# A change to a kernel

A Trainium2 kernel in raw Bass. Each change is traced through the code before it is run; then its result is given, and at the end why.

## The inputs

From the reference program:

~~~python
kernel_name = 'mk_cond_resid_d1_seqx_r2_cf21ce'
_drawn_inputs = setup_inputs
def setup_inputs(seed: int=0):
    np.random.seed(seed)
    _w = jnp.asarray
    def _rec_inputs():
        import jax
        import jax.numpy as jnp
        _rk = jax.random.key(seed)
        x = -0.0003929 + 0.9999 * jax.random.normal(jax.random.fold_in(_rk, 1), (32, 512, 512), jnp.float32)
        _lenS = 512 - jax.random.randint(jax.random.fold_in(_rk, 7), (32,), 0, max(1, 512 // 4) + 1, jnp.int32)
        _lenS2 = 512 - jax.random.randint(jax.random.fold_in(_rk, 8), (32,), 0, max(1, 512 // 4) + 1, jnp.int32)
        fside_Bx1x1024x16_0 = 0.00222621 + 0.99962 * jax.random.normal(jax.random.fold_in(_rk, 11), (32, 1, 512, 16), jnp.float32)
        cond_1024 = -0.00745576 + 0.997402 * jax.random.normal(jax.random.fold_in(_rk, 12), (32, 512), jnp.float32)
        return (x, fside_Bx1x1024x16_0, cond_1024)
    x, fside_Bx1x1024x16_0, cond_1024 = _rec_inputs()
    def _L0_cond_setup():
        import jax, jax.numpy as jnp
        import numpy as np
        B, F_, IN, OUT, R = (32, 256, 512, 512, 16)
        key = jax.random.key(seed)
        ks = jax.random.split(key, 6)
        x = jax.random.normal(ks[0], (B, F_, IN), dtype=jnp.float32)
        u = jax.random.normal(ks[1], (B, 1, OUT, R), dtype=jnp.float32)
        v = jax.random.normal(ks[2], (B, 1, IN, R), dtype=jnp.float32)
        b = jax.random.normal(ks[3], (B, 1, OUT), dtype=jnp.float32)
        lim = 1.0 / np.sqrt(IN)
        W = jax.random.uniform(ks[4], (OUT, IN), minval=-lim, maxval=lim, dtype=jnp.float32)
        fc_bias = jax.random.uniform(ks[5], (OUT,), minval=-lim, maxval=lim, dtype=jnp.float32)
        return {'x': x, 'u': u, 'v': v, 'b': b, 'W': W, 'fc_bias': fc_bias}
    _L0_cond_all = _L0_cond_setup()
    _L0_cond_in = {k: v for k, v in _L0_cond_all.items() if k in ('W', 'fc_bias')}
    del _L0_cond_all
    return {'x': x, 'fside_Bx1x1024x16_0': fside_Bx1x1024x16_0, 'cond_1024': cond_1024, 'L0_cond_W': _L0_cond_in['W'], 'L0_cond_fc_bias': _L0_cond_in['fc_bias']}
def setup_inputs(seed=0):
    import zlib
    import numpy as np
    out = dict(_drawn_inputs(seed))
    spreads = {}
    factors = {'fside_Bx1x1024x16_0': 8.0, 'L0_cond_fc_bias': 3.98}
    for name, (base, spread) in spreads.items():
        noise = np.random.default_rng([zlib.crc32(name.encode()), seed]).standard_normal(out[name].shape)
        drawn = base * np.exp(spread * noise) if base else spread * noise
        out[name] = jnp.asarray(drawn.astype(out[name].dtype))
    for name, factor in factors.items():
        out[name] = (out[name] * factor).astype(out[name].dtype)
    return out
~~~

## The kernel

This version passes the check below.

~~~python
from contextlib import ExitStack
import concourse.bass as bass
from concourse import mybir
P = 128
UNROLL = 4
def cond_residual_kernel(nc, x_t, w_t, factors, cond, fc_bias, out_t):
    fp32 = mybir.dt.float32
    fp32r = mybir.dt.float32r
    ALU = mybir.AluOpType
    ACT = mybir.ActivationFunctionType
    BATCHES, FEATURES, ROWS = x_t.shape
    CHUNKS = FEATURES // P
    GROUPS = BATCHES // UNROLL
    RANK = factors.shape[0] // UNROLL
    UPDATE_SCALE = 1.0 / (FEATURES * RANK)
    X_SLOTS = UNROLL
    SLOTS = 2
    STACK = 4
    TILES = P // (STACK * RANK)
    STACK_DMAS = 5 * TILES
    HALF = CHUNKS // 2
    PIECEWISE = 2
    WARM_UPS = 5
    ctx = ExitStack()
    with ctx:
        def sb(name, shape, dt):
            return ctx.enter_context(nc.sbuf_tensor(name, shape, dt))
        def ps(name, shape, dt):
            return ctx.enter_context(nc.psum_tensor(name, shape, dt))
        def sem(name):
            return ctx.enter_context(nc.semaphore(name))
        base_w = sb("base_w", [P, CHUNKS, FEATURES], fp32)
        full_w = sb("full_w", [P, CHUNKS, FEATURES], fp32)
        w_high = [sb(f"w_high{s}", [P, CHUNKS, FEATURES], fp32r) for s in range(SLOTS)]
        w_low = [sb(f"w_low{s}", [P, CHUNKS, FEATURES], fp32r) for s in range(SLOTS)]
        x_in = [sb(f"x_in{s}", [P, CHUNKS, ROWS], fp32) for s in range(X_SLOTS)]
        x_high = [sb(f"x_high{s}", [P, CHUNKS, ROWS], fp32r) for s in range(SLOTS)]
        x_low = [sb(f"x_low{s}", [P, CHUNKS, ROWS], fp32r) for s in range(SLOTS)]
        result = [sb(f"result{s}", [P, CHUNKS, ROWS], fp32) for s in range(SLOTS)]
        f_first = sb("f_first", [P, FEATURES], fp32)
        f_parts = sb("f_parts", [UNROLL * RANK, GROUPS, 3, FEATURES], fp32)
        f_stack = [sb(f"f_stack{s}", [P, 2, FEATURES], fp32r) for s in range(SLOTS)]
        cond_sb = sb("cond_sb", [P, BATCHES, CHUNKS], fp32)
        fc_sb = sb("fc_sb", [P, CHUNKS], fp32)
        bias = sb("bias", [P, BATCHES * CHUNKS], fp32)
        idle = sb("idle", [P, ROWS], mybir.dt.bfloat16)
        idle_gelu = sb("idle_gelu", [P, 1], fp32)
        update = ps("update", [P, CHUNKS, FEATURES], fp32)
        y = [ps(f"y{m}", [P, ROWS], fp32) for m in range(CHUNKS)]
        f_first_loaded = sem("f_first_loaded")
        f_loaded = [sem("f_loaded_group0"), sem("f_loaded_rest")]
        bias_loaded = sem("bias_loaded")
        w_loaded = [sem(f"w_loaded{c}") for c in range(CHUNKS)]
        x_first_loaded = [sem(f"x_first_loaded{c}") for c in range(CHUNKS)]
        x_loaded = [sem(f"x_loaded{s}") for s in range(X_SLOTS)]
        f_high_ready = sem("f_high_ready")
        f_low_ready = sem("f_low_ready")
        stacked = [sem(f"stacked{s}") for s in range(SLOTS)]
        bias_ready = sem("bias_ready")
        idle_zeroed = sem("idle_zeroed")
        f_first_zeroed = sem("f_first_zeroed")
        update_ready = sem("update_ready")
        full_w_ready = sem("full_w_ready")
        w_high_ready = sem("w_high_ready")
        w_low_ready = sem("w_low_ready")
        x_high_ready = sem("x_high_ready")
        x_low_ready = sem("x_low_ready")
        y_ready = sem("y_ready")
        gelu_ready = sem("gelu_ready")
        result_ready = sem("result_ready")
        stored = [sem(f"stored{s}") for s in range(SLOTS)]
        def made(b):
            if isinstance(b, int) and b < PIECEWISE:
                return CHUNKS * (b + 1)
            return CHUNKS * PIECEWISE + b - (PIECEWISE - 1)
        def piecewise(t, j):
            return isinstance(t, int) and UNROLL * t + j < PIECEWISE
        def batch_chunks(dram, b, chunks):
            return dram[bass.ds(b, 1)].rearrange("a (p c) f -> p (a c) f", c=CHUNKS)[:, chunks, :]
        def groups(engine, step):
            for j in range(UNROLL):
                step(0, j)
            with engine.Fori(1, GROUPS - 1) as t:
                for j in range(UNROLL):
                    step(t, j)
            for j in range(UNROLL):
                step(GROUPS - 1, j)
        def is_first(t, j):
            return isinstance(t, int) and t == 0 and j == 0
        def is_last(t, j):
            return isinstance(t, int) and t == GROUPS - 1 and j == UNROLL - 1
        def next_batch(t, j):
            return t + (j + 1) // UNROLL, (j + 1) % UNROLL
        block = ctx.enter_context(nc.Block())
        @block.sync
        def _(sp):
            def load_x(t, j):
                sp.dma_start(x_in[j][:, :, :],
                             batch_chunks(x_t, UNROLL * t + j, slice(0, CHUNKS))).then_inc(x_loaded[j], 16)
            def stack_factors(t, j):
                parts = f_parts[j * RANK:(j + 1) * RANK, bass.ds(t, 1), :, :].rearrange("r a h i -> r (a h) i")
                slot = j % SLOTS
                high, low = parts[:, 0:1, :], parts[:, 1:2, :]
                for copy in range(TILES):
                    row = copy * STACK * RANK
                    for g, sides, pair in ((0, slice(0, 2), high.to_broadcast([RANK, 2, FEATURES])),
                                           (1, slice(0, 2), parts[:, 0:2, :]),
                                           (2, slice(0, 1), low), (2, slice(1, 2), high),
                                           (3, slice(0, 2), low.to_broadcast([RANK, 2, FEATURES]))):
                        sp.dma_start(f_stack[slot][row + g * RANK:row + (g + 1) * RANK, sides, :].bitcast(fp32),
                                     pair).then_inc(stacked[slot], 16)
            for c in range(CHUNKS):
                sp.dma_start(base_w[:, c, :], w_t[:, c, :]).then_inc(w_loaded[c], 16)
                if c == 0:
                    sp.wait_ge(f_first_zeroed, 1)
                    sp.dma_start(f_first[0:RANK, :], factors[0:RANK, 0, :]).then_inc(f_first_loaded, 16)
                if c == 1:
                    sp.dma_start(f_parts[:, 0, 2, :], factors[:, 0, :]).then_inc(f_loaded[0], 16)
                sp.dma_start(x_in[0][:, c, :],
                             x_t[0].rearrange("(p c) f -> p c f", c=CHUNKS)[:, c, :]).then_inc(x_first_loaded[c], 16)
            load_x(0, 1)
            sp.dma_start(cond_sb[:, :, :], cond).then_inc(bias_loaded, 16)
            sp.dma_start(fc_sb[:, :], fc_bias).then_inc(bias_loaded, 16)
            sp.wait_ge(f_low_ready, 1)
            stack_factors(0, 1)
            stack_factors(0, 2)
            sp.dma_start(f_parts[:, 1:GROUPS, 2, :], factors[:, 1:GROUPS, :]).then_inc(f_loaded[1], 16)
            for j in range(2, X_SLOTS):
                load_x(0, j)
            def step(t, j):
                b = UNROLL * t + j
                last_group = isinstance(t, int) and t == GROUPS - 1
                if not (last_group and j >= UNROLL - 3):
                    t3, j3 = t + (j + 3) // UNROLL, (j + 3) % UNROLL
                    sp.wait_ge(update_ready, made(b + 1))
                    stack_factors(t3, j3)
                parts = [slice(0, HALF), slice(HALF, CHUNKS)]
                if is_last(t, j):
                    parts[1:] = [slice(m, m + 1) for m in range(HALF, CHUNKS)]
                for n, part in enumerate(parts):
                    sp.wait_ge(result_ready, 2 * b + n + 1)
                    sp.dma_start(batch_chunks(out_t, b, part),
                                 result[j % SLOTS][:, part, :]).then_inc(stored[j % SLOTS], 16)
                if j == 0 and not last_group:
                    sp.wait_ge(f_low_ready, t + 2)
                if not last_group:
                    load_x(t + 1, j)
            groups(sp, step)
            sp.wait_ge(stored[0], 2 * 16 * BATCHES // SLOTS)
            sp.wait_ge(stored[1], 2 * 16 * BATCHES // SLOTS + 16 * (HALF - 1))
        @block.scalar
        def _(act):
            def split_factors(t):
                act.wait_ge(f_loaded[0 if isinstance(t, int) and t == 0 else 1], 16)
                nc.scalar.activation(f_parts[:, bass.ds(t, 1), 0, :].bitcast(fp32r),
                                     f_parts[:, bass.ds(t, 1), 2, :], ACT.Copy).then_inc(f_high_ready, 1)
            def split_x(t, j):
                act.wait_ge(x_loaded[j], 16 * (t + 1) if j else 16 * t)
                b = UNROLL * t + j
                if not (isinstance(t, int) and b < SLOTS):
                    act.wait_ge(y_ready, CHUNKS * (b - 1))
                nc.scalar.activation(x_high[j % SLOTS][:, :, :], x_in[j][:, :, :],
                                     ACT.Copy).then_inc(x_high_ready, 1)
            def split_w(t, j):
                act.wait_ge(full_w_ready, made(UNROLL * t + j))
                nc.scalar.activation(w_high[j % SLOTS][:, :, :], full_w[:, :, :],
                                     ACT.Copy).then_inc(w_high_ready, 1)
            def high_pieces(b, c):
                if b == 0:
                    act.wait_ge(x_first_loaded[c], 16)
                else:
                    act.wait_ge(x_loaded[b], 16)
                nc.scalar.activation(x_high[b][:, c, :], x_in[b][:, c, :], ACT.Copy).then_inc(x_high_ready, 1)
                act.wait_ge(full_w_ready, CHUNKS * b + c + 1)
                nc.scalar.activation(w_high[b][:, c, :], full_w[:, c, :], ACT.Copy).then_inc(w_high_ready, 1)
            act.wait_ge(idle_zeroed, 1)
            nc.scalar.activation(idle_gelu[:, :], idle[:, 0:1], ACT.Gelu)
            for c in range(CHUNKS):
                high_pieces(0, c)
                if c == 0:
                    split_factors(0)
            def step(t, j):
                b = UNROLL * t + j
                last_group = isinstance(t, int) and t == GROUPS - 1
                tn, jn = next_batch(t, j)
                if piecewise(tn, jn):
                    for c in range(CHUNKS // 2):
                        high_pieces(b + 1, c)
                elif not is_last(t, j):
                    split_x(tn, jn)
                    if piecewise(t, j):
                        split_w(tn, jn)
                for m in range(CHUNKS):
                    act.wait_ge(y_ready, CHUNKS * b + m + 1)
                    if m == 0 and not (isinstance(t, int) and b < SLOTS):
                        act.wait_ge(stored[j % SLOTS], 2 * 16 * (UNROLL // SLOTS * t + j // SLOTS))
                    if m == 0 and is_first(t, j):
                        act.wait_ge(bias_ready, 1)
                    nc.scalar.activation(result[j % SLOTS][:, m, :], y[m][:, :], ACT.Gelu,
                                         bias=bias[:, bass.ds(b * CHUNKS + m, 1)]).then_inc(gelu_ready, 1)
                    if m == 0 and not is_last(t, j) and not piecewise(t, j):
                        split_w(tn, jn)
                if piecewise(tn, jn):
                    for c in range(CHUNKS // 2, CHUNKS):
                        high_pieces(b + 1, c)
                if j == 0 and not last_group:
                    split_factors(t + 1)
            groups(act, step)
        @block.vector
        def _(dve):
            def low_part(out, whole, high, ready):
                nc.vector.tensor_tensor(out, whole, high.bitcast(fp32), ALU.subtract).then_inc(ready, 1)
            def full_weights(chunks):
                nc.vector.scalar_tensor_tensor(full_w[:, chunks, :], update[:, chunks, :], UPDATE_SCALE,
                                               base_w[:, chunks, :], ALU.mult, ALU.add).then_inc(full_w_ready, 1)
            def low_factors(t):
                dve.wait_ge(f_high_ready, t + 1)
                low_part(f_parts[:, bass.ds(t, 1), 1, :].bitcast(fp32r), f_parts[:, bass.ds(t, 1), 2, :],
                         f_parts[:, bass.ds(t, 1), 0, :], f_low_ready)
            def pieces(b, c):
                n, one = CHUNKS * b + c + 1, slice(c, c + 1)
                dve.wait_ge(update_ready, n)
                if b == 0:
                    dve.wait_ge(w_loaded[c], 16)
                else:
                    dve.wait_ge(w_high_ready, n - CHUNKS)
                    dve.wait_ge(w_low_ready, n - CHUNKS)
                full_weights(one)
                dve.wait_ge(x_high_ready, n)
                low_part(x_low[b][:, one, :], x_in[b][:, one, :], x_high[b][:, one, :], x_low_ready)
                dve.wait_ge(w_high_ready, n)
                low_part(w_low[b][:, one, :], full_w[:, one, :], w_high[b][:, one, :], w_low_ready)
            nc.vector.memset(f_first[:, :], 0.0).then_inc(f_first_zeroed, 1)
            for c in range(CHUNKS):
                pieces(0, c)
                if c == 0:
                    low_factors(0)
            dve.wait_ge(bias_loaded, 2 * 16)
            nc.vector.tensor_tensor(bias[:, :].rearrange("p (b m) -> p b m", m=CHUNKS), cond_sb[:, :, :],
                                    fc_sb[:, :].rearrange("p (a m) -> p a m", a=1)
                                    .to_broadcast([P, BATCHES, CHUNKS]), ALU.add).then_inc(bias_ready, 1)
            def add_x(t, j, chunks):
                dve.wait_ge(gelu_ready, CHUNKS * (UNROLL * t + j) + chunks.stop)
                part = result[j % SLOTS][:, chunks, :]
                nc.vector.tensor_tensor(part, part, x_in[j][:, chunks, :], ALU.add).then_inc(result_ready, 1)
            def finish_previous(t, j):
                if not is_first(t, j):
                    tp, jp = (t, j - 1) if j else (t - 1, UNROLL - 1)
                    add_x(tp, jp, slice(HALF, CHUNKS))
                if j == 1 and not (isinstance(t, int) and t == GROUPS - 1):
                    low_factors(t + 1)
            def step(t, j):
                b = UNROLL * t + j
                tn, jn = next_batch(t, j)
                slot = jn % SLOTS
                if piecewise(tn, jn):
                    for c in range(CHUNKS):
                        pieces(b + 1, c)
                elif not is_last(t, j):
                    dve.wait_ge(update_ready, made(b + 1))
                    dve.wait_ge(w_high_ready, made(b))
                    dve.wait_ge(w_low_ready, made(b))
                    full_weights(slice(0, CHUNKS))
                if not piecewise(t, j):
                    finish_previous(t, j)
                if not is_last(t, j) and not piecewise(tn, jn):
                    dve.wait_ge(x_high_ready, made(b + 1))
                    low_part(x_low[slot][:, :, :], x_in[jn][:, :, :], x_high[slot][:, :, :], x_low_ready)
                    dve.wait_ge(w_high_ready, made(b + 1))
                    low_part(w_low[slot][:, :, :], full_w[:, :, :], w_high[slot][:, :, :], w_low_ready)
                if piecewise(t, j):
                    finish_previous(t, j)
                add_x(t, j, slice(0, HALF))
            groups(dve, step)
            for m in range(HALF, CHUNKS):
                add_x(GROUPS - 1, UNROLL - 1, slice(m, m + 1))
        @block.gpsimd
        def _(pool):
            nc.gpsimd.memset(idle[:, :], 0.0).then_inc(idle_zeroed, 1)
        @block.tensor
        def _(pe):
            def high_high(slot, m, c):
                nc.tensor.matmul(y[m][:, :], w_high[slot][:, c, m * P:(m + 1) * P], x_high[slot][:, c, :],
                                 start=(c == 0), stop=False)
            def high_low(slot, m, c):
                nc.tensor.matmul(y[m][:, :], w_high[slot][:, c, m * P:(m + 1) * P], x_low[slot][:, c, :],
                                 start=False, stop=False)
            def low_high(slot, m, c):
                mm = nc.tensor.matmul(y[m][:, :], w_low[slot][:, c, m * P:(m + 1) * P], x_high[slot][:, c, :],
                                      start=False, stop=(c == CHUNKS - 1))
                if c == CHUNKS - 1:
                    mm.then_inc(y_ready, 1)
            def piece(b, c):
                n = CHUNKS * b + c + 1
                if c == CHUNKS - 1:
                    pe.wait_ge(x_low_ready, n)
                    pe.wait_ge(w_low_ready, n)
                    for m in range(CHUNKS):
                        high_high(b, m, c)
                        high_low(b, m, c)
                        low_high(b, m, c)
                    return
                pe.wait_ge(x_high_ready, n)
                pe.wait_ge(w_high_ready, n)
                for m in range(CHUNKS):
                    if b > 0 and c == 0:
                        pe.wait_ge(gelu_ready, CHUNKS * (b - 1) + m + 1)
                    high_high(b, m, c)
                pe.wait_ge(x_low_ready, n)
                for m in range(CHUNKS):
                    high_low(b, m, c)
                pe.wait_ge(w_low_ready, n)
                for m in range(CHUNKS):
                    low_high(b, m, c)
            def first_update(c):
                nc.tensor.matmul(update[:, c, :], f_first[:, c * P:(c + 1) * P], f_first[:, :],
                                 start=True, stop=True).then_inc(update_ready, 1)
            def rank_update(t, j):
                slot = j % SLOTS
                b = UNROLL * t + j
                uses = UNROLL // SLOTS * t + (j // SLOTS + 1 if slot else j // SLOTS)
                pe.wait_ge(stacked[slot], 16 * STACK_DMAS * uses)
                pe.wait_ge(full_w_ready, made(b - 1))
                for c in range(CHUNKS):
                    tile = slice(c % TILES * STACK * RANK, (c % TILES + 1) * STACK * RANK)
                    mm = nc.tensor.matmul(update[:, c, :], f_stack[slot][tile, 0, c * P:(c + 1) * P],
                                          f_stack[slot][tile, 1, :], start=True, stop=True)
                    if piecewise(t, j) or c == CHUNKS - 1:
                        mm.then_inc(update_ready, 1)
            pe.wait_ge(idle_zeroed, 1)
            for _ in range(WARM_UPS):
                nc.tensor.matmul(y[0][:, :], idle[:, 0:P], idle[:, :], start=True, stop=True)
            pe.wait_ge(f_first_loaded, 16)
            for c in range(CHUNKS - 1):
                first_update(c)
            for c in range(CHUNKS):
                if c == 1:
                    first_update(CHUNKS - 1)
                if c == CHUNKS // 2:
                    rank_update(0, 1)
                piece(0, c)
            def step(t, j):
                b = UNROLL * t + j
                slot = j % SLOTS
                if is_first(t, j):
                    return
                if piecewise(t, j):
                    for c in range(CHUNKS):
                        if c == CHUNKS // 2:
                            rank_update(*next_batch(t, j))
                        piece(b, c)
                    return
                if not is_last(t, j):
                    rank_update(*next_batch(t, j))
                pe.wait_ge(w_high_ready, made(b))
                pe.wait_ge(x_low_ready, made(b))
                for m in range(CHUNKS):
                    pe.wait_ge(gelu_ready, CHUNKS * (b - 1) + m + 1)
                    for c in range(CHUNKS):
                        high_high(slot, m, c)
                        high_low(slot, m, c)
                    if m == 0:
                        pe.wait_ge(w_low_ready, made(b))
                    for c in range(CHUNKS):
                        low_high(slot, m, c)
            groups(pe, step)
def kernel(x, fside_Bx1x1024x16_0, cond_1024, L0_cond_W, L0_cond_fc_bias):
    import numpy as np
    import concourse.bacc as bacc
    from concourse import mybir as _mybir
    from concourse.bass_utils import run_bass_kernel_spmd
    x = np.asarray(x)
    batches, rows, features = x.shape
    chunks = features // P
    rank = fside_Bx1x1024x16_0.shape[-1]
    x_t = np.ascontiguousarray(x.transpose(0, 2, 1))
    w_t = np.ascontiguousarray(np.asarray(L0_cond_W).reshape(P, chunks, P, chunks).transpose(2, 3, 1, 0)
                               .reshape(P, chunks, features))
    factors = np.asarray(fside_Bx1x1024x16_0).reshape(batches // UNROLL, UNROLL, P, chunks, rank)
    factors = np.ascontiguousarray(factors.transpose(1, 4, 0, 3, 2).reshape(UNROLL * rank, batches // UNROLL, features))
    cond = np.ascontiguousarray(np.asarray(cond_1024).reshape(batches, P, chunks).transpose(1, 0, 2))
    fc_bias = np.ascontiguousarray(np.asarray(L0_cond_fc_bias).reshape(P, chunks))
    nc = bacc.Bacc("TRN2", target_bir_lowering=False, num_devices=1)
    arrays = {"x_t": x_t, "w_t": w_t, "factors": factors, "cond": cond, "fc_bias": fc_bias}
    args = [nc.dram_tensor(name, a.shape, _mybir.dt.from_np(a.dtype), kind="ExternalInput").ap()
            for name, a in arrays.items()]
    out_t = nc.dram_tensor("out_t", x_t.shape, _mybir.dt.float32, kind="ExternalOutput").ap()
    cond_residual_kernel(nc, *args, out_t)
    got = run_bass_kernel_spmd(nc, [arrays], core_ids=[0])
    return np.ascontiguousarray(got.results[0]["out_t"].transpose(0, 2, 1))
~~~

## The check

Each version is built for the chip and then run in the instruction-level simulator with its race detector on. The run must end, and the outputs must be finite and agree with the reference within bounds. A version can fail by a data race, a semaphore race, a deadlock, NaN or inf, wrong values, a read of memory that it has not written, or a refusal by the build. The simulator fills memory that was never written with NaN and refuses most reads of bytes that still belong to an earlier tile.

## Change 1, to the kernel above

~~~diff
--- before.py
+++ after.py
@@ -15,12 +15,13 @@
     UPDATE_SCALE = 1.0 / (FEATURES * RANK)
     X_SLOTS = UNROLL
     SLOTS = 2
-    STACK = 4
-    TILES = P // (STACK * RANK)
+    TILES = 2
+    TILE = P // TILES
     STACK_DMAS = 5 * TILES
     HALF = CHUNKS // 2
     PIECEWISE = 2
     WARM_UPS = 5
+    PHASES = ((0, 1), (2, 3), (1, 0), (3, 2))
     ctx = ExitStack()
     with ctx:
         def sb(name, shape, dt):
@@ -37,7 +38,7 @@
         x_high = [sb(f"x_high{s}", [P, CHUNKS, ROWS], fp32r) for s in range(SLOTS)]
         x_low = [sb(f"x_low{s}", [P, CHUNKS, ROWS], fp32r) for s in range(SLOTS)]
         result = [sb(f"result{s}", [P, CHUNKS, ROWS], fp32) for s in range(SLOTS)]
-        f_first = sb("f_first", [P, FEATURES], fp32)
+        f_first = sb("f_first", [RANK, FEATURES], fp32)
         f_parts = sb("f_parts", [UNROLL * RANK, GROUPS, 3, FEATURES], fp32)
         f_stack = [sb(f"f_stack{s}", [P, 2, FEATURES], fp32r) for s in range(SLOTS)]
         cond_sb = sb("cond_sb", [P, BATCHES, CHUNKS], fp32)
@@ -58,13 +59,13 @@
         stacked = [sem(f"stacked{s}") for s in range(SLOTS)]
         bias_ready = sem("bias_ready")
         idle_zeroed = sem("idle_zeroed")
-        f_first_zeroed = sem("f_first_zeroed")
         update_ready = sem("update_ready")
         full_w_ready = sem("full_w_ready")
         w_high_ready = sem("w_high_ready")
         w_low_ready = sem("w_low_ready")
         x_high_ready = sem("x_high_ready")
         x_low_ready = sem("x_low_ready")
+        half_summed = sem("half_summed")
         y_ready = sem("y_ready")
         gelu_ready = sem("gelu_ready")
         result_ready = sem("result_ready")
@@ -89,6 +90,10 @@
             return isinstance(t, int) and t == 0 and j == 0
         def is_last(t, j):
             return isinstance(t, int) and t == GROUPS - 1 and j == UNROLL - 1
+        def is_whole(t, j):
+            return piecewise(t, j) or is_last(t, j)
+        def half_rows(half):
+            return slice(half * TILE, (half + 1) * TILE)
         def next_batch(t, j):
             return t + (j + 1) // UNROLL, (j + 1) % UNROLL
         block = ctx.enter_context(nc.Block())
@@ -102,22 +107,16 @@
                 slot = j % SLOTS
                 high, low = parts[:, 0:1, :], parts[:, 1:2, :]
                 for copy in range(TILES):
-                    row = copy * STACK * RANK
+                    row = copy * TILE
                     for g, sides, pair in ((0, slice(0, 2), high.to_broadcast([RANK, 2, FEATURES])),
                                            (1, slice(0, 2), parts[:, 0:2, :]),
                                            (2, slice(0, 1), low), (2, slice(1, 2), high),
                                            (3, slice(0, 2), low.to_broadcast([RANK, 2, FEATURES]))):
                         sp.dma_start(f_stack[slot][row + g * RANK:row + (g + 1) * RANK, sides, :].bitcast(fp32),
                                      pair).then_inc(stacked[slot], 16)
+            sp.dma_start(f_first[:, :], factors[0:RANK, 0, :]).then_inc(f_first_loaded, 16)
             for c in range(CHUNKS):
                 sp.dma_start(base_w[:, c, :], w_t[:, c, :]).then_inc(w_loaded[c], 16)
-                if c == 0:
-                    sp.wait_ge(f_first_zeroed, 1)
-                    sp.dma_start(f_first[0:RANK, :], factors[0:RANK, 0, :]).then_inc(f_first_loaded, 16)
-                if c == 1:
-                    sp.dma_start(f_parts[:, 0, 2, :], factors[:, 0, :]).then_inc(f_loaded[0], 16)
-                sp.dma_start(x_in[0][:, c, :],
-                             x_t[0].rearrange("(p c) f -> p c f", c=CHUNKS)[:, c, :]).then_inc(x_first_loaded[c], 16)
             load_x(0, 1)
             sp.dma_start(cond_sb[:, :, :], cond).then_inc(bias_loaded, 16)
             sp.dma_start(fc_sb[:, :], fc_bias).then_inc(bias_loaded, 16)
@@ -173,6 +172,11 @@
                 nc.scalar.activation(x_high[b][:, c, :], x_in[b][:, c, :], ACT.Copy).then_inc(x_high_ready, 1)
                 act.wait_ge(full_w_ready, CHUNKS * b + c + 1)
                 nc.scalar.activation(w_high[b][:, c, :], full_w[:, c, :], ACT.Copy).then_inc(w_high_ready, 1)
+            for c in range(CHUNKS):
+                act.dma_start(x_in[0][:, c, :],
+                              x_t[0].rearrange("(p c) f -> p c f", c=CHUNKS)[:, c, :]).then_inc(x_first_loaded[c], 16)
+                if c == 0:
+                    act.dma_start(f_parts[:, 0, 2, :], factors[:, 0, :]).then_inc(f_loaded[0], 16)
             act.wait_ge(idle_zeroed, 1)
             nc.scalar.activation(idle_gelu[:, :], idle[:, 0:1], ACT.Gelu)
             for c in range(CHUNKS):
@@ -191,7 +195,7 @@
                     if piecewise(t, j):
                         split_w(tn, jn)
                 for m in range(CHUNKS):
-                    act.wait_ge(y_ready, CHUNKS * b + m + 1)
+                    act.wait_ge(y_ready, CHUNKS * b + (m if is_whole(t, j) else m // TILES * TILES + 1) + 1)
                     if m == 0 and not (isinstance(t, int) and b < SLOTS):
                         act.wait_ge(stored[j % SLOTS], 2 * 16 * (UNROLL // SLOTS * t + j // SLOTS))
                     if m == 0 and is_first(t, j):
@@ -230,7 +234,6 @@
                 low_part(x_low[b][:, one, :], x_in[b][:, one, :], x_high[b][:, one, :], x_low_ready)
                 dve.wait_ge(w_high_ready, n)
                 low_part(w_low[b][:, one, :], full_w[:, one, :], w_high[b][:, one, :], w_low_ready)
-            nc.vector.memset(f_first[:, :], 0.0).then_inc(f_first_zeroed, 1)
             for c in range(CHUNKS):
                 pieces(0, c)
                 if c == 0:
@@ -290,6 +293,30 @@
                                       start=False, stop=(c == CHUNKS - 1))
                 if c == CHUNKS - 1:
                     mm.then_inc(y_ready, 1)
+            def half_product(w, x, half, m, c, first, last):
+                rows = half_rows(half)
+                return nc.tensor.matmul(y[m][:, :], w[rows, c, m * P:(m + 1) * P], x[rows, c, :],
+                                        start=first, stop=last)
+            def halves(b, slot, phase):
+                tiles = PHASES[phase]
+                opens = phase < CHUNKS // TILES
+                if opens:
+                    pe.wait_ge(gelu_ready, CHUNKS * (b - 1) + max(tiles) + 1)
+                else:
+                    pe.wait_ge(half_summed, CHUNKS * (b - PIECEWISE) + max(tiles) + 1)
+                for c in range(CHUNKS):
+                    for half, m in enumerate(tiles):
+                        half_product(w_high[slot], x_high[slot], half, m, c, opens and c == 0, False)
+                    for half, m in enumerate(tiles):
+                        half_product(w_high[slot], x_low[slot], half, m, c, False, False)
+                if phase == 0:
+                    pe.wait_ge(w_low_ready, made(b))
+                for c in range(CHUNKS):
+                    for half, m in enumerate(tiles):
+                        mm = half_product(w_low[slot], x_high[slot], half, m, c, False,
+                                          not opens and c == CHUNKS - 1)
+                        if c == CHUNKS - 1:
+                            mm.then_inc(half_summed if opens else y_ready, 1)
             def piece(b, c):
                 n = CHUNKS * b + c + 1
                 if c == CHUNKS - 1:
@@ -322,9 +349,9 @@
                 pe.wait_ge(stacked[slot], 16 * STACK_DMAS * uses)
                 pe.wait_ge(full_w_ready, made(b - 1))
                 for c in range(CHUNKS):
-                    tile = slice(c % TILES * STACK * RANK, (c % TILES + 1) * STACK * RANK)
-                    mm = nc.tensor.matmul(update[:, c, :], f_stack[slot][tile, 0, c * P:(c + 1) * P],
-                                          f_stack[slot][tile, 1, :], start=True, stop=True)
+                    rows = half_rows(c % TILES)
+                    mm = nc.tensor.matmul(update[:, c, :], f_stack[slot][rows, 0, c * P:(c + 1) * P],
+                                          f_stack[slot][rows, 1, :], start=True, stop=True)
                     if piecewise(t, j) or c == CHUNKS - 1:
                         mm.then_inc(update_ready, 1)
             pe.wait_ge(idle_zeroed, 1)
@@ -354,6 +381,10 @@
                     rank_update(*next_batch(t, j))
                 pe.wait_ge(w_high_ready, made(b))
                 pe.wait_ge(x_low_ready, made(b))
+                if not is_last(t, j):
+                    for phase in range(CHUNKS):
+                        halves(b, slot, phase)
+                    return
                 for m in range(CHUNKS):
                     pe.wait_ge(gelu_ready, CHUNKS * (b - 1) + m + 1)
                     for c in range(CHUNKS):
~~~

### Trace

1. The diff, hunk by hunk.
- Constants: `STACK` goes; `TILES = 2`, `TILE = 64`, `STACK_DMAS` stays 10; `PHASES` is new.
- `f_first` becomes `[16, 512]`.
- `f_first_zeroed` goes, `half_summed` comes.
- Helpers `is_whole`, `half_rows`.
- SP: `row = copy * TILE`; the `f_first` load moves first, without its wait; the loads of `x_in[0]` and `f_parts[:, 0, 2, :]` leave SP.
- ACT issues those loads.
- ACT's `y_ready` wait gets a new count.
- The DVE memset of `f_first` goes.
- PE: `half_product` and `halves`, writing `y[m]` from 64-row tiles, using `gelu_ready`, `half_summed`, `w_low_ready`, `y_ready`.
- `rank_update` uses `half_rows`.
- PE `step` runs four phases for batches 2 to 30.

2. Constants. Old `TILES = 128 // 64 = 2` and old `row = copy * 64`. The new values are equal, and `half_rows(c % 2)` gives 0:64 or 64:128, as the old `tile` did. Five DMAs per copy and two copies match `STACK_DMAS`.

3. `f_first`. Is anything unwritten read once the memset is gone? The DMA writes all 16 × 512 fp32 from `factors[0:RANK, 0, :]`. `first_update` reads `f_first[:, c*128:(c+1)*128]` and `f_first[:, :]`, both 16 partitions from partition 0, behind `pe.wait_ge(f_first_loaded, 16)`. The output `update[:, c, :]` is 128 × 512 fp32, one bank per c. The dropped rows held zeros, so the product is unchanged. The only wait removed is `sp.wait_ge(f_first_zeroed, 1)`, which guarded the memset alone. All four first updates use one row position and four different banks.

4. Loads moved to ACT. They are fp32 to fp32 copies with no cast, and ACT is an HWDGE issuer. Each has its own semaphore. Readers of `x_in[0][:, c, :]`: ACT behind `x_first_loaded[c] >= 16`, DVE behind `x_high_ready >= n`. `split_factors(0)` waits `f_loaded[0] >= 16`. SP's later `load_x(1, 0)` overwrites `x_in[0]` after `result_ready >= 2`, which follows the DVE reads. The later load into `f_parts[:, 1:GROUPS, 2, :]` touches other bytes. The neighbouring Gelu on `idle_gelu` shares no operand with these DMAs.

5. Phases for batch 2, slot 0. `opens = phase < 2`.
- Phase 0: rows 0:64 into `y[0]`, rows 64:128 into `y[1]`, `start` at c = 0. `half_summed` reaches 1, 2.
- Phase 1: rows 0:64 into `y[2]`, rows 64:128 into `y[3]`. `half_summed` reaches 3, 4.
- Phase 2: rows 0:64 into `y[1]`, rows 64:128 into `y[0]`. `y_ready` 9 is for `y[1]`, 10 for `y[0]`.
- Phase 3: rows 0:64 into `y[3]`, rows 64:128 into `y[2]`. `y_ready` 11, 12.

Each `y[m]` gets both halves of K, three products, four chunks, and one `start=True` on its first matmul, in the `w_high` by `x_high` loop at c = 0. Weight and x rows match, since both are sliced by `rows`. `update` holds 4 banks and `y` 4 banks, one each, so no start clears another group's bits. The sums equal the old ones up to fp32 order.

6. Do two row tiles meet in one bank? The Trainium skill, "PSUM — Partial Sum Buffer", warns that TensorE writes from different row tiles into one bank collide unless software orders them. Within a phase the two tiles write different banks.
- `y[0]` and `y[1]` change tile at phase 2, which waits `half_summed >= 4*(b-2) + 1 + 1`: 2 for b = 2, 62 for b = 17, 114 for b = 30. Batches 2 to 30 add 4 each, so value 4(b−2)+2 is the last matmul of phase 0.
- Phase 3 waits `4*(b-2) + 3 + 1`: 4, 64, 116, the last matmul of phase 1.
- Across batches, phase 0 of b+1 writes `y[0]` from rows 0:64 after rows 64:128 wrote it in phase 2. It waits `gelu_ready >= 4*b + 2`, and those gelus waited on `y_ready` 4b+2. Phase 1 waits `4*b + 4`, behind `y_ready` 4b+4.
- Full-array batch 1 to batch 2: waits `gelu_ready` 6 and 8, the gelus of batch 1. Batch 30 to full-array batch 31: `gelu_ready >= 120 + m + 1` per bank.

The increments sit on the matmuls themselves, and the Trainium skill, "TensorE: Matmul & The Clock Gate", states that matmuls start and end in program order. Each count therefore names one matmul.

7. ACT's wait. For non-whole batches `m // 2 * 2 + 1` gives 1, 1, 3, 3, so the values are 4b+2, 4b+2, 4b+4, 4b+4. For b = 2: 10, 10, 12, 12. By step 5, 10 covers `y[1]` and `y[0]`, and 12 covers `y[3]` and `y[2]`. While ACT reads `y[0]` and `y[1]`, PE writes `y[3]` and `y[2]`, different banks. For b = 0, 1, 31 the count remains 4b+m+1, and those batches increment in m order. `is_whole` with a register `t` returns False through `isinstance`, so the offset is a Python integer.

8. Other users of `y_ready`. `split_x` for batch b waits `4*(b-1)`, the end of batch b−2; every batch still adds 4, so `x_high[slot]` is free. `split_w` and the DVE writes of `x_low`, `w_low` chain from ACT's progress past that wait: `x_high_ready` and `w_high_ready` at `made(b+1)` come after it. Inputs of the phases: `w_high_ready` and `x_low_ready` at `made(b)` before phase 0, and `w_low_ready` before the first `w_low` matmul in phase 0; later phases follow on the same queue.

9. Is there a cycle? PE at batch b, for b from 2 to 30, needs `gelu_ready` 4(b−1)+2 before any `y` matmul, where it formerly needed +1. ACT in step b−1 runs `split_x(b)`, gelu 0, `split_w(b)`, gelus 1 to 3. `split_w(b)` waits `full_w_ready >= made(b)`, which needs `update_ready >= made(b)` from `rank_update(b)`, issued at the start of PE step b−1. Gelu 0 needs phase 2 of b−1, which needs gelus of b−2 and PE's own `half_summed`, behind the waits of `rank_update(b)` and those for the inputs of batch b−1. `rank_update(b+1)` waits `full_w_ready >= made(b)` and `stacked`, whose SP issue in step b−2 waits `update_ready >= made(b-1)`. For b = 2, `split_w(2)` comes before the gelus of batch 1 and needs `update_ready` 9, from `rank_update(0, 2)` issued at c = 2 of batch 1. Every wait points to earlier work. At start-up SP's `f_low_ready` wait depends on ACT's `f_parts` load, issued before any ACT wait.

10. Legality. `half_product` uses fp32r operands of 64 partitions starting at 0 or 64, both operands at the same start, 128 weight columns, N = 512, fp32 output at PSUM partition 0. The start partitions lie in 0/32/64/96 and agree between operands. `first_update` is fp32 with K = 16 at partition 0. One semaphore is swapped for another, and SBUF does not grow. `4*(b-2) + 2` is an expression in the loop register, peaking at 116.

11. Weighing. No fault was found in values, waits, banks or unwritten reads. The riskiest new access is phase 2 and 3 accumulating into `y[m]` from the other row tile, closed by `pe.wait_ge(half_summed, CHUNKS * (b - PIECEWISE) + max(tiles) + 1)`. Next is ACT reading `y[0]`, which finishes second in its phase, closed by the 4b+2 count. The version should pass.

Verdict before the run: it passes the check (chance of passing: 85 in 100).

### Result

The version passed the check. It also gave the right result on a Trainium2 chip.

## Why change 1 passed

A near version failed with a data race:

~~~text
PsumBankConflict: PSUM bank conflict (core 0): PE WRITE(y1) and the earlier PE WRITE(y1) both use PSUM bank 5, partitions 0-31, and nothing orders them: the earlier instruction is PE instruction #141 and engine PE is only synchronized with PE instructions through #113. PSUM collision: two Tensor Engine matmuls from different row tiles (stationary operands at SBUF partitions 64 and 0, tiling mode 64x128) write the same PSUM bank quadrant (partitions 0-127 and 0-127) without ordering. The PE array runs different row tiles of one tiling mode concurrently; on trn2 this is NRT error 1004 (PSUM_COLLISION) at 4 or more fp32 columns per matmul and silently wrong sums at 1-2 columns.
[cut]
~~~

From that version to this one:

~~~diff
--- before.py
+++ after.py
@@ -66,4 +66,5 @@
         x_high_ready = sem("x_high_ready")
         x_low_ready = sem("x_low_ready")
+        half_summed = sem("half_summed")
         y_ready = sem("y_ready")
         gelu_ready = sem("gelu_ready")
@@ -302,4 +303,6 @@
                 if opens:
                     pe.wait_ge(gelu_ready, CHUNKS * (b - 1) + max(tiles) + 1)
+                else:
+                    pe.wait_ge(half_summed, CHUNKS * (b - PIECEWISE) + max(tiles) + 1)
                 for c in range(CHUNKS):
                     for half, m in enumerate(tiles):
@@ -313,6 +316,6 @@
                         mm = half_product(w_low[slot], x_high[slot], half, m, c, False,
                                           not opens and c == CHUNKS - 1)
-                        if not opens and c == CHUNKS - 1:
-                            mm.then_inc(y_ready, 1)
+                        if c == CHUNKS - 1:
+                            mm.then_inc(half_summed if opens else y_ready, 1)
             def piece(b, c):
                 n = CHUNKS * b + c + 1
~~~

The weak place is the switch of row tile inside one accumulation group. `PHASES = ((0, 1), (2, 3), (1, 0), (3, 2))` has phase 0 write `y[1]` from rows 64:128 and phase 2 write it again from rows 0:64; `y[0]`, `y[2]` and `y[3]` switch likewise. The Trainium skill, "PSUM — Partial Sum Buffer", states that different row tiles cannot use one bank at the same time and that software must synchronise them. The message gives the same rule.

The near version has no wait before phases 2 and 3. Its message names two PE writes of `y1` in bank 5, with stationary operands at partitions 64 and 0 and nothing ordering them. That fits phase 0 followed by phase 2, likely in batch 2; the message names no batch.

The passing version adds `mm.then_inc(half_summed if opens else y_ready, 1)` on the last matmul of each tile and `pe.wait_ge(half_summed, CHUNKS * (b - PIECEWISE) + max(tiles) + 1)`. For b = 2, phase 2 waits for 2, both increments of phase 0, and phase 3 waits for 4, both of phase 1. Each batch from 2 to 30 adds 4, so the counts reach 114 and 116 at b = 30. The opening phases were already covered by `gelu_ready`, which follows the previous batch's `y_ready`. The chip run also gave the right result.

The trace in hindsight. Step 6 decided it: it named the rule on row tiles sharing a PSUM bank, found the tile switch at phases 2 and 3, and closed it with the `half_summed` wait, whose values 2, 62, 114 and 4, 64, 116 recount correctly. One figure in step 10 is wrong: `4*(b-2) + 2` peaks at 114, at b = 30, as step 6 has it, and 116 belongs to the `4*(b-2) + 4` of phase 3; in the register loop, which ends at b = 27, the two reach only 102 and 104. The verdict does not rest on that figure. The run settles that the build accepts the 64-partition fp32r operands at partitions 0 and 64 and the K = 16 `first_update` of step 10, and that the waits of step 9 form no cycle.

To carry over. When a change splits K over row tiles of one tiling mode that accumulate into one PSUM bank, find each point where a bank quadrant passes from one row tile to another and check that a semaphore wait that covers the earlier tile's last matmul (directly, or through a later signal such as `gelu_ready` behind `y_ready`) or an explicit drain stands there, with a wait's count worked out per batch. Program order on the PE queue does not cover that handover.
